# A change to a kernel

A Trainium2 kernel in Tile. Each change is traced through the code before it is run; then its result is given, and at the end why.

## The inputs

From the reference program:

~~~python
kernel_name = 'mk_prb_d1_jaxref_r4_9d34b8'
_drawn_inputs = setup_inputs
def setup_inputs(seed: int=0):
    np.random.seed(seed)
    _w = jnp.asarray
    def _L0_attn_setup():
        import jax, jax.numpy as jnp
        import numpy as np
        B, L, C, H, W = (4, 1024, 256, 16, 128)
        D = C // H
        STRIDE = W // 2
        def _local_attention(x, w_qkv, b_qkv, w_out, b_out):
            b, l, c = x.shape
            pad = -l % W
            x = jnp.pad(x, ((0, 0), (0, pad), (0, 0)))
            lp = l + pad
            qkv = (x @ w_qkv + b_qkv).reshape(b, lp, 3, H, D).transpose(2, 0, 3, 1, 4)
            q, k, v = (qkv[0], qkv[1], qkv[2])
            nw = (lp - W) // STRIDE + 1
            idx = jnp.arange(nw)[:, None] * STRIDE + jnp.arange(W)[None, :]
            qw = q[:, :, idx, :]
            kw = k[:, :, idx, :]
            vw = v[:, :, idx, :]
            scores = jnp.einsum('bhnqd,bhnkd->bhnqk', qw, kw) / jnp.sqrt(jnp.float32(D))
            probs = jax.nn.softmax(scores, axis=-1)
            ow = jnp.einsum('bhnqk,bhnkd->bhnqd', probs, vw)
            o = ow.transpose(0, 2, 3, 1, 4).reshape(b, nw * W, c)
            o = o @ w_out + b_out
            return o[:, :l, :]
        key = jax.random.key(seed)
        k0, k1, k2 = jax.random.split(key, 3)
        s = 0.02
        return {'x': jax.random.normal(k0, (B, L, C), jnp.float32), 'w_qkv': jax.random.normal(k1, (C, 3 * C), jnp.float32) * s, 'b_qkv': jnp.zeros((3 * C,), jnp.float32), 'w_out': jax.random.normal(k2, (C, C), jnp.float32) * s, 'b_out': jnp.zeros((C,), jnp.float32)}
    _L0_attn_in = _L0_attn_setup()
    def _L0_ffn_setup():
        import jax, jax.numpy as jnp
        import numpy as np
        TOP_K = 2
        key = jax.random.key(seed)
        k1, k2, k3, k4 = jax.random.split(key, 4)
        B, T, D, H, E = (2, 512, 256, 512, 8)
        x = jax.random.normal(k1, (B, T, D), dtype=jnp.float32)
        w12 = jax.random.normal(k2, (E, 2 * H, D), dtype=jnp.float32) * D ** (-0.5)
        w3 = jax.random.normal(k3, (E, D, H), dtype=jnp.float32) * H ** (-0.5)
        gate_w = jax.random.normal(k4, (E, D), dtype=jnp.float32) * D ** (-0.5)
        return {'x': x, 'w12': w12, 'w3': w3, 'gate_w': gate_w}
    _L0_ffn_in = _L0_ffn_setup()
    _d = {'L0_attn_x': _L0_attn_in['x'], 'L0_attn_w_qkv': _L0_attn_in['w_qkv'], 'L0_attn_b_qkv': _L0_attn_in['b_qkv'], 'L0_attn_w_out': _L0_attn_in['w_out'], 'L0_attn_b_out': _L0_attn_in['b_out'], 'L0_ffn_w12': _L0_ffn_in['w12'], 'L0_ffn_w3': _L0_ffn_in['w3'], 'L0_ffn_gate_w': _L0_ffn_in['gate_w']}
    _x0 = _d['L0_attn_x']
    _d['L0_attn_x'] = jax.random.normal(jax.random.fold_in(jax.random.key(seed), 1), (8, 512, 256), dtype=_x0.dtype)
    del _x0
    return _d
def setup_inputs(seed=0):
    import zlib
    import numpy as np
    out = dict(_drawn_inputs(seed))
    spreads = {'L0_attn_b_qkv': (0.0, 0.285), 'L0_attn_b_out': (0.0, 0.1)}
    factors = {'L0_attn_w_qkv': 7.014}
    for name, (base, spread) in spreads.items():
        noise = np.random.default_rng([zlib.crc32(name.encode()), seed]).standard_normal(out[name].shape)
        drawn = base * np.exp(spread * noise) if base else spread * noise
        out[name] = jnp.asarray(drawn.astype(out[name].dtype))
    for name, factor in factors.items():
        out[name] = (out[name] * factor).astype(out[name].dtype)
    return out
~~~

## The kernel

This version passes the check below.

~~~python
from contextlib import ExitStack
import concourse.bass as bass
import concourse.tile as tile
from concourse import mybir
from concourse.masks import make_identity
from concourse._compat import with_exitstack
F32 = mybir.dt.float32
I32 = mybir.dt.int32
AF = mybir.ActivationFunctionType
ALU = mybir.AluOpType
AX = mybir.AxisListType
PSUM = bass.MemoryType.PSUM
DRAM = bass.MemoryType.DRAM
PE = mybir.EngineType.PE
P = 128
B, L, C = 8, 512, 256
HEADS, D = 16, 16
W, STRIDE = 128, 64
NWIN = L // W
LQ = (NWIN - 1) * STRIDE + W
E, FF = 8, 512
KC = C // P
FC = FF // P
NT = L // P
HP = 32
NJ = P // HP
NG = HEADS // NJ
VW = 18
EPS = 1e-5
MASKED = -1e38
TT = B * NT
SLOTS = 2 * TT + E - 1
W3AT = KC * 2 * FF
EW = W3AT + FC * C
FIRST = 6
SCAN = 16
@with_exitstack
def tile_attn_moe_block(
    ctx: ExitStack,
    tc: tile.TileContext,
    x: bass.AP,
    w_qk: bass.AP,
    b_qk: bass.AP,
    w_v: bass.AP,
    b_v: bass.AP,
    w_out: bass.AP,
    b_out: bass.AP,
    w12t: bass.AP,
    w3t: bass.AP,
    gate_wt: bass.AP,
    out: bass.AP,
):
    nc = tc.nc
    const = ctx.enter_context(tc.tile_pool(name="const", bufs=1))
    res = ctx.enter_context(tc.tile_pool(name="res", bufs=1))
    small = ctx.enter_context(tc.tile_pool(name="small", bufs=2))
    k4 = ctx.enter_context(tc.tile_pool(name="k4", bufs=2))
    k5 = ctx.enter_context(tc.tile_pool(name="k5", bufs=4))
    k2 = ctx.enter_context(tc.tile_pool(name="k2", bufs=9))
    k1 = ctx.enter_context(tc.tile_pool(name="k1", bufs=12))
    ps_h = ctx.enter_context(tc.tile_pool(name="ps_h", bufs=4, space=PSUM))
    ps_m = ctx.enter_context(tc.tile_pool(name="ps_m", bufs=2, space=PSUM))
    ps_y = ctx.enter_context(tc.tile_pool(name="ps_y", bufs=2, space=PSUM))
    dram = ctx.enter_context(tc.tile_pool(name="dram", bufs=1, space=DRAM))
    xg = dram.tile([SLOTS * P, C], F32, name="xg")
    yg = dram.tile([SLOTS * P, C], F32, name="yg")
    rd = [dram.tile([NT, P, C], F32, tag=f"rd{b}", name=f"rd{b}") for b in range(B)]
    wall = res.tile([P, E * EW], F32, name="wall")
    x_all = wall[:, : TT * C].rearrange("p (t c) -> p t c", c=C)
    xn_all = wall[:, 5 * EW : 5 * EW + TT * C].rearrange("p (t c) -> p t c", c=C)
    xnT = [res.tile([P, KC, LQ], F32, tag=f"xnT{b}", name=f"xnT{b}") for b in range(B)]
    for b in range(B):
        nc.sync.dma_start(
            out=x_all[:, b * NT : (b + 1) * NT, :],
            in_=x[b].rearrange("(t p) c -> p t c", p=P),
        )
    zero = const.tile([P, C], F32, name="zero")
    nc.gpsimd.memset(zero, 0.0)
    nc.sync.dma_start(
        out=xg.rearrange("(i p) c -> p i c", p=P),
        in_=zero.unsqueeze(1).to_broadcast([P, SLOTS, C]),
    )
    gw = const.tile([P, KC, E], F32, name="gw")
    nc.gpsimd.dma_start(out=gw, in_=gate_wt.rearrange("(k p) e -> p k e", p=P))
    wqk = const.tile([P, KC, 2, NG, P], F32, name="wqk")
    nc.gpsimd.dma_start(
        out=wqk, in_=w_qk.rearrange("(k p) s g m -> p k s g m", p=P)
    )
    wv = const.tile([P, KC, HEADS * VW], F32, name="wv")
    nc.gpsimd.dma_start(out=wv, in_=w_v.rearrange("(k p) m -> p k m", p=P))
    wo = const.tile([P, KC, C], F32, name="wo")
    nc.gpsimd.dma_start(out=wo, in_=w_out.rearrange("(k p) c -> p k c", p=P))
    bqk = const.tile([P, 2 * NG], F32, name="bqk")
    nc.gpsimd.dma_start(out=bqk, in_=b_qk)
    bv = const.tile([P, HEADS * VW], F32, name="bv")
    nc.gpsimd.dma_start(out=bv, in_=b_v.partition_broadcast(P))
    bo = const.tile([P, C], F32, name="bo")
    nc.gpsimd.dma_start(out=bo, in_=b_out.partition_broadcast(P))
    ident = const.tile([P, P], F32, name="ident")
    make_identity(nc, ident)
    eps = const.tile([P, 1], F32, name="eps")
    nc.gpsimd.memset(eps, EPS)
    order = const.tile([P, E], F32, name="order")
    for e in range(E):
        nc.gpsimd.memset(order[:, e : e + 1], float(e - E))
    order_b = order.unsqueeze(1).to_broadcast([P, TT, E])
    mpads = []
    for i in range(2):
        mpad = const.tile([P, NG, P], F32, tag=f"mpad{i}", name=f"mpad{i}")
        nc.gpsimd.memset(mpad, 0.0)
        mpads.append(mpad)
    ones = const.tile([P, P], F32, name="ones")
    nc.gpsimd.memset(ones, 1.0)
    earlier = const.tile([P, P], F32, name="earlier")
    nc.gpsimd.affine_select(
        out=earlier,
        in_=ones,
        compare_op=ALU.is_gt,
        fill=0.0,
        base=0,
        pattern=[[1, P]],
        channel_multiplier=-1,
    )
    counti = const.tile([P, SLOTS], I32, name="counti")
    nc.gpsimd.iota(counti, pattern=[[1, SLOTS]], base=0, channel_multiplier=0)
    count = const.tile([P, SLOTS], F32, name="count")
    nc.gpsimd.tensor_copy(count, counti)
    scores = ps_y.tile([P, TT, E], F32, tag="y", name="scores")
    def prologue(b):
        xt = x_all[:, b * NT : (b + 1) * NT, :]
        xn = xn_all[:, b * NT : (b + 1) * NT, :]
        mv = small.tile([P, NT, 2], F32, tag="mv", name="mv")
        for t in range(NT):
            st = small.tile([P, 6], F32, tag="st", name="st")
            nc.vector.bn_stats(st, xt[:, t, :])
            nc.vector.bn_aggr(mv[:, t, :], st)
        rstd = small.tile([P, NT], F32, tag="rstd", name="rstd")
        nc.scalar.activation(rstd, mv[:, :, 1], AF.Sqrt, bias=eps)
        nc.vector.reciprocal(rstd, rstd)
        for t in range(NT):
            nc.vector.tensor_scalar(
                xn[:, t, :],
                xt[:, t, :],
                mv[:, t, 0:1],
                rstd[:, t : t + 1],
                ALU.subtract,
                ALU.mult,
            )
        rest = k4.tile([P, KC, L], F32, tag="k4", name="xnTall")
        for k in range(KC):
            pt = ps_h.tile([P, L], F32, tag="h", name="pt")
            for t in range(NT):
                nc.tensor.transpose(
                    pt[:, t * P : (t + 1) * P], xn[:, t, k * P : (k + 1) * P], ident
                )
            nc.scalar.copy(rest[:, k, :], pt)
        nc.gpsimd.tensor_copy(xnT[b], rest[:, :, :LQ])
        for t in range(NT):
            for k in range(KC):
                nc.tensor.matmul(
                    scores[:, b * NT + t, :],
                    rest[:, k, t * P : (t + 1) * P],
                    gw[:, k, :],
                    start=(k == 0),
                    stop=(k == KC - 1),
                )
    def over_e(t):
        return t.unsqueeze(2).to_broadcast([P, TT, E])
    desk = [
        wall[:, TT * C + i * TT * E : TT * C + (i + 1) * TT * E].rearrange(
            "p (t e) -> p t e", e=E
        )
        for i in range(6)
    ]
    idx = [const.tile([P, TT], I32, tag=f"idx{i}", name=f"idx{i}") for i in range(2)]
    p1 = const.tile([P, TT], F32, name="p1")
    p2 = const.tile([P, TT], F32, name="p2")
    expert = const.tile([P, SLOTS], I32, name="expert")
    def route():
        s, hit, one1, rest, one2, both = desk
        m1 = small.tile([P, TT], F32, tag="m1", name="m1")
        m2 = small.tile([P, TT], F32, tag="m2", name="m2")
        first = small.tile([P, TT], F32, tag="first", name="first")
        def first_best(sc, m, one):
            nc.vector.tensor_reduce(m, sc, AX.X, ALU.max)
            nc.vector.tensor_tensor(hit, sc, over_e(m), ALU.is_ge)
            nc.vector.tensor_tensor(hit, hit, order_b, ALU.mult)
            nc.vector.tensor_reduce(first, hit, AX.X, ALU.min)
            nc.vector.tensor_tensor(one, order_b, over_e(first), ALU.is_equal)
        nc.vector.tensor_copy(s, scores)
        first_best(s, m1, one1)
        nc.vector.scalar_tensor_tensor(rest, one1, MASKED, s, ALU.mult, ALU.add)
        first_best(rest, m2, one2)
        nc.vector.tensor_tensor(both, one1, one2, ALU.add)
        scan = []
        for i in range(2):
            t = const.tile([P, SCAN + TT, E], F32, tag=f"scan{i}", name=f"scan{i}")
            nc.gpsimd.memset(t[:, :SCAN, :], 0.0)
            scan.append(t)
        nc.vector.tensor_copy(scan[0][:, SCAN:, :], both)
        step, a = 1, 0
        while step < TT:
            nc.vector.tensor_tensor(
                scan[1 - a][:, SCAN:, :],
                scan[a][:, SCAN:, :],
                scan[a][:, SCAN - step : SCAN + TT - step, :],
                ALU.add,
            )
            step, a = 2 * step, 1 - a
        pr = ps_m.tile([P, TT + 1, E], F32, tag="m", name="rank")
        nc.tensor.matmul(
            pr.rearrange("p t e -> p (t e)"),
            ones,
            scan[a][:, SCAN - 1 :, :].rearrange("p t e -> p (t e)"),
            start=True,
            stop=False,
            skip_group_check=True,
        )
        nc.tensor.matmul(
            pr[:, :TT, :].rearrange("p t e -> p (t e)"),
            earlier,
            both.rearrange("p t e -> p (t e)"),
            start=False,
            stop=True,
            skip_group_check=True,
        )
        nc.vector.tensor_tensor(p2, m2, m1, ALU.subtract)
        nc.scalar.activation(p2, p2, AF.Exp)
        nc.vector.tensor_scalar(p1, p2, 1.0, None, ALU.add)
        nc.vector.reciprocal(p1, p1)
        nc.vector.tensor_tensor(p2, p2, p1, ALU.mult)
        full = small.tile([P, E, TT], F32, tag="full", name="full", bufs=1)
        nc.vector.scalar_tensor_tensor(
            full,
            count[:, :TT].unsqueeze(1).to_broadcast([P, E, TT]),
            float(P),
            pr[:, TT, :].unsqueeze(2).to_broadcast([P, E, TT]),
            ALU.mult,
            ALU.is_lt,
        )
        tiles = [
            const.tile([P, E + E], F32, tag=f"tiles{i}", name=f"tiles{i}")
            for i in range(2)
        ]
        for t in tiles:
            nc.gpsimd.memset(t[:, :E], 0.0)
        nc.vector.tensor_reduce(tiles[0][:, E:], full, AX.X, ALU.add)
        step, i = 1, 0
        while step < E:
            nc.vector.tensor_tensor(
                tiles[1 - i][:, E:],
                tiles[i][:, E:],
                tiles[i][:, E - step : 2 * E - step],
                ALU.add,
            )
            step, i = 2 * step, 1 - i
        base = tiles[i][:, E - 1 : 2 * E - 1]
        slot = hit
        nc.vector.scalar_tensor_tensor(
            slot,
            base.unsqueeze(1).to_broadcast([P, TT, E]),
            float(P),
            pr[:, :TT, :],
            ALU.mult,
            ALU.add,
        )
        for one, ix in ((one1, idx[0]), (one2, idx[1])):
            nc.vector.tensor_tensor(one, one, slot, ALU.mult)
            nc.vector.tensor_reduce(first, one, AX.X, ALU.add)
            nc.vector.tensor_copy(ix, first)
        ge = small.tile([P, SLOTS, E - 1], F32, tag="ge", name="ge", bufs=1)
        nc.vector.tensor_tensor(
            ge,
            count.unsqueeze(2).to_broadcast([P, SLOTS, E - 1]),
            base[:, 1:].unsqueeze(1).to_broadcast([P, SLOTS, E - 1]),
            ALU.is_ge,
        )
        ef = small.tile([P, SLOTS], F32, tag="ef", name="ef", bufs=1)
        nc.vector.tensor_reduce(ef, ge, AX.X, ALU.add)
        nc.vector.tensor_scalar(expert, ef, float(EW), None, ALU.mult)
    def dispatch():
        for t in range(TT):
            for ix in idx:
                nc.gpsimd.indirect_dma_start(
                    out=xg,
                    out_offset=bass.IndirectOffsetOnAxis(ap=ix[:, t : t + 1], axis=0),
                    in_=xn_all[:, t, :],
                    in_offset=None,
                )
    def load_experts():
        for e in range(E):
            at = e * EW
            nc.sync.dma_start(
                out=wall[:, at : at + W3AT].rearrange("p (k h) -> p k h", k=KC),
                in_=w12t[e].rearrange("(k p) h -> p k h", p=P),
            )
            nc.sync.dma_start(
                out=wall[:, at + W3AT : at + EW].rearrange("p (k c) -> p k c", k=FC),
                in_=w3t[e].rearrange("(k p) c -> p k c", p=P),
            )
    def attention(b):
        xb = k4.tile([P, NT, C], F32, tag="k4", name=f"xb{b}")
        nc.sync.dma_start(out=xb, in_=x[b].rearrange("(t p) c -> p t c", p=P))
        nc.gpsimd.tensor_tensor(
            xb, xb, bo.unsqueeze(1).to_broadcast([P, NT, C]), ALU.add
        )
        qT = k5.tile([P, NG, LQ], F32, tag="k5", name=f"qT{b}")
        kT = k5.tile([P, NG, LQ], F32, tag="k5", name=f"kT{b}")
        for g in range(NG):
            for side, dst in ((0, qT), (1, kT)):
                pq = ps_m.tile([P, 512], F32, tag="m", name="pq")
                for k in range(KC):
                    nc.tensor.matmul(
                        pq[:, :LQ],
                        wqk[:, k, side, g, :],
                        xnT[b][:, k, :],
                        start=(k == 0),
                        stop=(k == KC - 1),
                    )
                bias = bqk[:, side * NG + g : side * NG + g + 1]
                if side == 0:
                    nc.vector.tensor_scalar(
                        dst[:, g, :], pq[:, :LQ], bias, D**-0.5, ALU.add, ALU.mult
                    )
                else:
                    nc.scalar.activation(
                        dst[:, g, :], pq[:, :LQ], AF.Identity, bias=bias
                    )
                yield
        for n in range(NWIN):
            yield from window(b, n, qT, kT, xb)
    def window(b, n, qT, kT, xb):
        w0 = n * STRIDE
        pv = ps_m.tile([P, 512], F32, tag="m", name="pval")
        for k in range(KC):
            nc.tensor.matmul(
                pv[:, : HEADS * VW],
                xnT[b][:, k, w0 : w0 + W],
                wv[:, k, :],
                start=(k == 0),
                stop=(k == KC - 1),
            )
        v = k1.tile([P, HEADS, VW], F32, tag="k1", name="v")
        nc.vector.tensor_tensor(
            v.rearrange("p h d -> p (h d)"), pv[:, : HEADS * VW], bv, ALU.add
        )
        yield
        mpad = mpads[b % 2]
        for j in range(NJ):
            rows = slice(j * HP, (j + 1) * HP)
            sc = ps_h.tile([P, NG, W], F32, tag="h", name="sc")
            for g in range(NG):
                nc.tensor.matmul(
                    sc[:, g, :],
                    qT[rows, g, w0 : w0 + W],
                    kT[rows, g, w0 : w0 + W],
                    start=True,
                    stop=True,
                )
            nc.vector.tensor_reduce(
                mpad[:, :, j * HP + D], sc, AX.X, ALU.max, negate=True
            )
            yield
        pm = ps_m.tile([P, 512], F32, tag="m", name="pm")
        for g in range(NG):
            nc.tensor.transpose(pm[:, g * P : (g + 1) * P], mpad[:, g, :], ident)
        qa = k2.tile([P, NG, W], F32, tag="k2", name="qa")
        nc.vector.tensor_tensor(
            qa, pm.rearrange("p (g q) -> p g q", g=NG), qT[:, :, w0 : w0 + W], ALU.add
        )
        yield
        prs = []
        for j in range(NJ):
            rows = slice(j * HP, (j + 1) * HP)
            st = ps_h.tile([P, NG, W], F32, tag="h", name="scT")
            for g in range(NG):
                nc.tensor.matmul(
                    st[:, g, :],
                    kT[rows, g, w0 : w0 + W],
                    qa[rows, g, :],
                    start=True,
                    stop=True,
                )
            pr = k2.tile([P, NG, W], F32, tag="k2", name="pr")
            nc.scalar.activation(pr, st, AF.Exp)
            prs.append(pr)
            yield
        po = ps_y.tile([P, 512], F32, tag="y", name="po")
        pw = po[:, : HEADS * VW].rearrange("p (h d) -> p h d", h=HEADS)
        for j in range(NJ):
            for g in range(NG):
                h = g * NJ + j
                nc.tensor.matmul(
                    pw[:, h, :], prs[j][:, g, :], v[:, h, :], start=True, stop=True
                )
        rden = small.tile([P, HEADS], F32, tag="rden", name="rden")
        nc.vector.reciprocal(rden, pw[:, :, D])
        o = k1.tile([P, HEADS, D], F32, tag="k1", name="o")
        nc.vector.tensor_tensor(
            o, pw[:, :, :D], rden.unsqueeze(2).to_broadcast([P, HEADS, D]), ALU.mult
        )
        yield
        pt = ps_y.tile([P, 512], F32, tag="y", name="pot")
        of = o.rearrange("p h d -> p (h d)")
        for k in range(KC):
            nc.tensor.transpose(
                pt[:, k * P : (k + 1) * P], of[:, k * P : (k + 1) * P], ident
            )
        oT = k1.tile([P, KC, W], F32, tag="k1", name="oT")
        nc.scalar.copy(oT.rearrange("p k q -> p (k q)"), pt[:, : KC * W])
        yield
        pp = ps_y.tile([P, 512], F32, tag="y", name="pp")
        for k in range(KC):
            nc.tensor.matmul(
                pp[:, :C], oT[:, k, :], wo[:, k, :], start=(k == 0), stop=(k == KC - 1)
            )
        r = k1.tile([P, C], F32, tag="k1", name="r")
        nc.vector.tensor_tensor(r, pp[:, :C], xb[:, n, :], ALU.add)
        nc.sync.dma_start(out=rd[b][n], in_=r)
        yield
    def fetch(i):
        g = k1.tile([P, C], F32, tag="k1", name="xgt")
        nc.sync.dma_start(out=g, in_=xg[i * P : (i + 1) * P, :])
        return g
    def turn(g):
        pt = ps_m.tile([P, 512], F32, tag="m", name="pxg")
        for k in range(KC):
            nc.tensor.transpose(
                pt[:, k * P : (k + 1) * P], g[:, k * P : (k + 1) * P], ident
            )
        gT = k1.tile([P, KC, P], F32, tag="k1", name="xgT")
        nc.scalar.copy(gT.rearrange("p k t -> p (k t)"), pt[:, : KC * P])
        return gT
    def hidden(gT, at):
        ph = []
        for half in range(2):
            p = ps_h.tile([P, FF], F32, tag="h", name=f"h{half + 1}")
            for k in range(KC):
                nc.tensor.matmul(
                    p,
                    gT[:, k, :],
                    wall[:, bass.ds(at + (k * 2 * FF + half * FF), FF)],
                    start=(k == 0),
                    stop=(k == KC - 1),
                )
            ph.append(p)
        s = k2.tile([P, FF], F32, tag="k2", name="silu")
        nc.scalar.activation(s, ph[0], AF.Silu)
        hid = k2.tile([P, FF], F32, tag="k2", name="hid")
        nc.vector.tensor_tensor(hid, ph[1], s, ALU.mult)
        return hid
    def turn_hidden(hid):
        pt = ps_m.tile([P, 512], F32, tag="m", name="phid")
        for f in range(FC):
            nc.tensor.transpose(
                pt[:, f * P : (f + 1) * P], hid[:, f * P : (f + 1) * P], ident
            )
        hT = k2.tile([P, FC, P], F32, tag="k2", name="hidT")
        nc.scalar.copy(hT.rearrange("p f t -> p (f t)"), pt)
        return hT
    def project(i, hT, at):
        py = ps_y.tile([P, 512], F32, tag="y", name="py")
        for f in range(FC):
            nc.tensor.matmul(
                py[:, :C],
                hT[:, f, :],
                wall[:, bass.ds(at + (W3AT + f * C), C)],
                start=(f == 0),
                stop=(f == FC - 1),
            )
        y = k1.tile([P, C], F32, tag="k1", name="y")
        nc.vector.tensor_copy(y, py[:, :C])
        nc.sync.dma_start(out=yg[i * P : (i + 1) * P, :], in_=y)
    def where(i):
        return nc.values_load(
            expert[0:1, i : i + 1],
            engines=(PE,),
            min_val=0,
            max_val=(E - 1) * EW,
            skip_runtime_bounds_check_because="a count of at most E - 1 times EW",
        )
    def experts():
        got = [fetch(0), fetch(1)]
        turned = turn(got[0])
        at = where(0)
        before = None
        for i in range(SLOTS):
            if i + 2 < SLOTS:
                got.append(fetch(i + 2))
            hid = hidden(turned, at)
            if i + 1 < SLOTS:
                turned = turn(got[i + 1])
                after = where(i + 1)
            if before is not None:
                project(*before)
            before = (i, turn_hidden(hid), at)
            at = after
        project(*before)
    def combine(b, t):
        T = b * NT + t
        r = k1.tile([P, C], F32, tag="k1", name="rc")
        nc.sync.dma_start(out=r, in_=rd[b][t])
        for ix, p in zip(idx, (p1, p2)):
            g = k1.tile([P, C], F32, tag="k1", name="yt")
            nc.gpsimd.indirect_dma_start(
                out=g,
                out_offset=None,
                in_=yg,
                in_offset=bass.IndirectOffsetOnAxis(ap=ix[:, T : T + 1], axis=0),
            )
            nc.vector.scalar_tensor_tensor(
                r, g, p[:, T : T + 1], r, ALU.mult, ALU.add
            )
        nc.sync.dma_start(out=out[b, t * P : (t + 1) * P, :], in_=r)
    def together(gens):
        gens = list(gens)
        live = []
        while gens or live:
            while gens and len(live) < 2:
                live.append(gens.pop(0))
            for g in list(live):
                if next(g, live) is live:
                    live.remove(g)
            yield
    for b in range(B):
        prologue(b)
    route()
    dispatch()
    load_experts()
    for _ in together(attention(b) for b in range(FIRST)):
        pass
    experts()
    done = [(b, t) for b in range(FIRST) for t in range(NT)]
    for n, _ in enumerate(together(attention(b) for b in range(FIRST, B))):
        if n % 2 and done:
            combine(*done.pop(0))
    for b, t in done:
        combine(b, t)
    for b in range(FIRST, B):
        for t in range(NT):
            combine(b, t)
def kernel(
    L0_attn_x,
    L0_attn_w_qkv,
    L0_attn_b_qkv,
    L0_attn_w_out,
    L0_attn_b_out,
    L0_ffn_w12,
    L0_ffn_w3,
    L0_ffn_gate_w,
):
    import numpy as np
    import concourse.bacc as bacc
    from concourse.bass_utils import run_bass_kernel_spmd
    w_qkv = np.asarray(L0_attn_w_qkv).reshape(C, 3, HEADS, D)
    b_qkv = np.asarray(L0_attn_b_qkv).reshape(3, HEADS, D)
    f32 = np.float32
    w_qk = np.zeros((C, 2, HEADS, HP), f32)
    w_qk[..., :D] = w_qkv[:, :2]
    b_qk = np.zeros((2, HEADS, HP), f32)
    b_qk[..., :D] = b_qkv[:2]
    b_qk[1, :, D] = 1.0
    w_v = np.zeros((C, HEADS, VW), f32)
    w_v[..., :D] = w_qkv[:, 2]
    b_v = np.zeros((HEADS, VW), f32)
    b_v[..., :D] = b_qkv[2]
    b_v[:, D] = 1.0
    ins = {
        "x": np.asarray(L0_attn_x),
        "w_qk": w_qk.reshape(C, 2, NG, P),
        "b_qk": b_qk.reshape(2 * NG, P).T,
        "w_v": w_v.reshape(C, HEADS * VW),
        "b_v": b_v.reshape(HEADS * VW),
        "w_out": np.asarray(L0_attn_w_out),
        "b_out": np.asarray(L0_attn_b_out),
        "w12t": np.asarray(L0_ffn_w12).transpose(0, 2, 1),
        "w3t": np.asarray(L0_ffn_w3).transpose(0, 2, 1),
        "gate_wt": np.asarray(L0_ffn_gate_w).T,
    }
    nc = bacc.Bacc("TRN2", target_bir_lowering=False, num_devices=1)
    arrays, args = {}, []
    for name, a in ins.items():
        a = np.ascontiguousarray(a)
        arrays[f"in_{name}"] = a
        args.append(
            nc.dram_tensor(
                f"in_{name}", a.shape, mybir.dt.from_np(a.dtype), kind="ExternalInput"
            ).ap()
        )
    args.append(nc.dram_tensor("out_0", (B, L, C), F32, kind="ExternalOutput").ap())
    with tile.TileContext(nc) as tc:
        tile_attn_moe_block(tc, *args)
    r = run_bass_kernel_spmd(nc, [arrays], core_ids=[0])
    return r.results[0]["out_0"]
~~~

## The check

Each version is built for the chip and then run in the instruction-level simulator with its race detector on. The run must end, and the outputs must be finite and agree with the reference within bounds. A version can fail by a data race, a semaphore race, a deadlock, NaN or inf, wrong values, a read of memory that it has not written, or a refusal by the build. The simulator fills memory that was never written with NaN and refuses most reads of bytes that still belong to an earlier tile. Tile gives a tile its slot at its first write; tiles of one tag take their slots in the order in which the code first writes them, while other ready work may be reordered; a deadlock over slots is found when the kernel is built.

## Change 1, to the kernel above

~~~diff
--- before.py
+++ after.py
@@ -146,7 +146,8 @@
                 ALU.subtract,
                 ALU.mult,
             )
-        rest = k4.tile([P, KC, L], F32, tag="k4", name="xnTall")
+        at = 4 * EW + b % 2 * KC * L
+        rest = wall[:, at : at + KC * L].rearrange("p (k l) -> p k l", k=KC)
         for k in range(KC):
             pt = ps_h.tile([P, L], F32, tag="h", name="pt")
             for t in range(NT):
@@ -522,13 +523,16 @@
                 if next(g, live) is live:
                     live.remove(g)
             yield
-    for b in range(B):
-        prologue(b)
-    route()
-    dispatch()
-    load_experts()
-    for _ in together(attention(b) for b in range(FIRST)):
-        pass
+    prologue(0)
+    prologue(1)
+    ahead = list(range(2, B))
+    for n, _ in enumerate(together(attention(b) for b in range(FIRST))):
+        if ahead and n % 3 == 2:
+            prologue(ahead.pop(0))
+            if not ahead:
+                route()
+                dispatch()
+                load_experts()
     experts()
     done = [(b, t) for b in range(FIRST) for t in range(NT)]
     for n, _ in enumerate(together(attention(b) for b in range(FIRST, B))):
~~~

### Trace

**Step 1. The diff, hunk by hunk.**
- Hunk 1, in `prologue`: `rest` stops being a `k4` tile with tag "k4" and becomes a view of `wall` at `4 * EW + b % 2 * KC * L`. The accesses touched are the ScalarE copy into `rest`, the GpSimd copy into `xnT[b]`, and the score matmuls.
- Hunk 2, the driver: prologues 0 and 1 run first. Prologues 2 to 7 are traced inside the loop over `together(...)`. `route()`, `dispatch()` and `load_experts()` follow the last of them. This touches the order of tags "h", "m", "y", "mv", "st", "rstd", and the lifetime of `scores`.

**Step 2. Where the view lies.**
W3AT = 2·2·512 = 2048, and EW = 2048 + 4·256 = 3072. `wall` holds 24576 floats per partition. Python reads `b % 2 * KC * L` as (b % 2)·1024. The ranges are:
- `x_all`: 0 to 8192 (TT·C = 32·256).
- `desk`: six pieces of 256 floats, 8192 to 9728.
- `rest`, even b: 12288 to 13312.
- `rest`, odd b: 13312 to 14336.
- `xn_all`: 15360 to 23552.

Does `rest` clip `desk` or `xn_all`? The first gap is 12288 − 9728 and the second is 15360 − 14336, both positive. The ranges are disjoint. The rearrange with k=KC gives [P, 2, 512], the old shape, so `rest[:, k, :]` and `rest[:, :, :LQ]` with LQ = 320 stay in bounds.

**Step 3. Legality and first writer of the view.**
ScalarE writes `rest[:, k, :]` in SBUF from PSUM `pt`. GpSimd reads it in SBUF, and TensorE reads [128, 128] slices as the stationary operand. All are fp32 at a start that is a multiple of four bytes, and no GpSimd operand is in PSUM. Both k halves are written with all 512 columns before `gpsimd.tensor_copy(xnT[b], rest[:, :, :LQ])`, so no NaN fill is read. `at` in `prologue` is local, and `load_experts` and `experts` have their own.

**Step 4. Reuse of the two halves.**
Prologue 0 writes 12288 onward, prologue 1 writes 13312 onward, and prologue 2 rewrites 12288 onward. Can prologue 2's ScalarE copy overtake prologue 0's GpSimd copy or its matmuls? Both are accesses of the one tile `wall`, and Tile records read-then-write pairs through the tile's access history and makes the semaphores. The write therefore waits for both readers. The same holds for prologue 7, the last, against 5. Attention reads `xnT[b]`, a tile of its own, never `rest`.

**Step 5. Expert weights over the view.**
Expert 4's DMA writes 12288 to 15360, over both halves. In code it comes from `load_experts()`, called only under `if not ahead`, after `prologue(7)`. The last readers of `rest` are recorded by then, so the DMA waits for them. The DMAs over `x_all`, `desk` and `xn_all` likewise follow the prologues, `route` and `dispatch` in code. No prologue comes after the load, so none reads weights as x.

**Step 6. The loop by hand.**
`attention` yields 2·NG = 8 times. Each window then yields 1 (v) + 4 (sc) + 1 (qa) + 4 (pr) + 1 (o) + 1 (oT) + 1 (r) = 13. With four windows the total is 60.
- n=0, 1: no prologue, with q/k projections of images 0 and 1.
- n=2: `prologue(2)`. Then n=5, 8, 11, 14 give images 3, 4, 5, 6.
- n=17: `prologue(7)`, `ahead` empties, and route, dispatch and load are traced once. After that `if ahead` is false.

A pair takes 61 rounds, the last one removing both generators. Attention 2 and 3 therefore begin at round n=61, long after `xnT[2]` and `xnT[3]` are written. Attention 0 and 1 begin after `prologue(0)` and `prologue(1)`. The loop has about 183 rounds, so `route()` is surely reached before `experts()`.

**Step 7. `scores` in the two-slot tag "y".**
`scores` takes a slot at the first matmul of prologue 0 and must keep it until `nc.vector.tensor_copy(s, scores)` in route. Do `po`, `pot` and `pp` now compete with it, or deadlock? The round at n=17 is the 18th yield: 8 projections, then v as 9, sc as 10 to 13, qa as 14, pr as 15 to 18. So both attentions stand just after the last `pr`, and the first `po` is written at n=18. No "y" tile comes between `scores` and its reader in code order. No cycle over "y" can form.

**Step 8. Accumulation bits of `scores`.**
Its groups are now far apart in time. The Trainium skill's PSUM page says a `first_mm` matmul clears bits over the whole 2 KiB bank on its quadrants, data staying. Each group runs k=0 then k=1 adjacent in trace order, and another group's start in that bank comes only after its stop. Attention matmuls between them write other tiles, and two live tiles never share a bank. PSUM is 4+2+2 = 8 banks, unchanged. The old partial sums are finished when a later start clears their bits, so values survive.

**Step 9. Tags "h" and "m" with new neighbours.**
`pt` in "h" has four slots. Around n=11, prologue 5's two `pt` tiles fall between `sc` tiles. Each `sc` is freed by its `tensor_reduce`, each `pt` by its ScalarE copy. That copy waits only for readers of the half two prologues back, all earlier in code. In "m", `rank` comes at n=17, when `pm` has already been read by `qa`. `rank`'s readers are VectorE ops inside route, needing `count` and `base` only. Every holder is freed by work traced earlier than the next claimant, apart from its own reader.

**Step 10. Queues.**
The sync queue gets the weight loads amid attention. Those over `desk` wait for route and those over `xn_all` for the dispatch scatters, while attention's later `rd[b][n]` stores may queue behind them. Does dispatch need any such store? It reads `xn_all` and `idx` and writes `xg`, none depending on `rd`. `route` reads no attention output. No loop closes. `xb0` and `xb1` are loaded at the first round, ahead of the weights. `k4` now holds only `xb`, two slots for two live images.

**Step 11. Remaining places.**
The "k2" count is not changed: prologue and route use no "k2" tile. At n=17 eight `pr` tiles are live, and `qa` was freed after its last matmul, within nine. `small` tags mv, st, rstd are used only by prologues. The const tiles in route are made once. `mpads[b % 2]` is used by pairs of opposite parity that end together. SBUF does not grow, since both former `k4` shapes were 4 KiB. Sqrt between Exps costs only table loads.

**Step 12. Weighing.**
No fault was found. The riskiest new access is the ScalarE write to `rest` in `wall` over bytes that GpSimd and TensorE read two prologues earlier and that the expert 4 DMA takes later. It is closed by all being views of one tracked tile, with `load_experts()` under `if not ahead`. The second risk, the held "y" slot, closes because the first `po` is at n=18. The forecast is that the build succeeds and the outputs agree.

Verdict before the run: it passes the check (chance of passing: 90 in 100).

### Result

The version passed the check. It also gave the right result on a Trainium2 chip.

## Why change 1 passed

A near version deadlocked:

~~~text
DeadlockException: Deadlock detected!
Tile pt_438 (needed by I-439, InstMatmult from kernel.py::153) is waiting for a slot of tag 'h' of pool 'ps_h' (bufs=4); all of that tag's slots are held by pt_304, pt_310, pt_370, pt_376.
Tile xnTall_303 (needed by I-309, InstTensorCopy from kernel.py::156) is waiting for a slot of tag 'k4' of pool 'k4' (bufs=2); all of that tag's slots are held by xb0_249, xb1_258.
If the tiles on a line above must be live at the same time, raise bufs= for their tag or give some of them another tag.
  line 594, in kernel: with tile.TileContext(nc) as tc:
~~~

From that version to this one:

~~~diff
--- before.py
+++ after.py
@@ -147,5 +147,6 @@
                 ALU.mult,
             )
-        rest = k4.tile([P, KC, L], F32, tag="k4", name="xnTall")
+        at = 4 * EW + b % 2 * KC * L
+        rest = wall[:, at : at + KC * L].rearrange("p (k l) -> p k l", k=KC)
         for k in range(KC):
             pt = ps_h.tile([P, L], F32, tag="h", name="pt")
~~~

The place most likely to break is slot order. With prologues traced inside the attention loop, `rest` must not wait for anything that attention releases later. The new line `rest = wall[:, at : at + KC * L].rearrange("p (k l) -> p k l", k=KC)` gives it bytes that need no slot. Its writer waits only for readers two prologues back, traced earlier.

The near version kept `rest = k4.tile(... tag="k4", name="xnTall")`. Attention 0 and 1 take both slots of `k4` for `xb` in the first round. Each is last read by `xb[:, n, :]` in its fourth window, traced at n=59. `prologue(2)` comes at n=2, so the message shows `xnTall_303` waiting on `xb0_249` and `xb1_258`.

Without `rest`, `nc.scalar.copy(rest[:, k, :], pt)` cannot run and its `pt` stays held. Prologues 2 and 3 likely own the four named holders `pt_304`, `pt_310`, `pt_370`, `pt_376`, and `pt_438` is likely prologue 4's first, at n=8. The first `sc` is written at n=9, behind `pt_438` in tag "h". The `xb` tiles can then never be released. The deciding rule, that tiles of one tag are first written in code order, is given with the check; the message names the held slots.

The trace in hindsight. The forecast was right. Steps 9 and 10 decided it: each `pt` is freed by a copy that waits only for earlier readers, and "`k4` now holds only `xb`". Step 12 ranked the overlap in `wall` and the "y" slot highest, and did not name the lifetime of `xb` against a `k4` claim by a prologue, which is the danger the near run shows. The recount agrees: 8 + 4·13 = 60 yields, 61 rounds a pair, `rest` at 12288 to 14336, first `po` in round n=18 after `route()` at n=17. The build settles the doubts about "y", "h" and "m" slots. The chip run also gave the right result.

To carry over. When a producer is moved into a loop whose iterations hold long-lived tiles, check each tag the two share: if the moved code waits for the holder's slot while it fills another tag that the work leading to the holder's last reader needs, the build deadlocks.
